# A change to a kernel

A Trainium2 kernel in raw Bass. Each change is traced through the code before it is run; then its result is given, and at the end why.

## The inputs

From the reference program:

~~~python
kernel_name = 'mk_flamingo_gated_d1_seqx_r8_8f1c74'
~~~

The reference program's inputs, by name, type and shape:

~~~text
x: float32 [64, 64, 128]
ctx_1024: float32 [64, 64, 128]
mask_BxS2_bk0: bool [64, 64]
g_xattn: float32 [1]
g_ffn: float32 [1]
L0_xattn_Wq: float32 [128, 1024]
L0_xattn_Wkv: float32 [128, 2048]
L0_xattn_Wout: float32 [1024, 128]
L0_xattn_bout: float32 [128]
L0_xattn_g_media: float32 [128]
L0_xattn_b_media: float32 [128]
L0_xattn_g_latent: float32 [128]
L0_xattn_b_latent: float32 [128]
L0_ffn_wqkv: float32 [2, 128, 1536]
L0_ffn_q_scale: float32 [2, 64]
L0_ffn_k_scale: float32 [2, 64]
L0_ffn_wo: float32 [2, 512, 128]
L0_ffn_ln_g: float32 [2, 128]
L0_ffn_ln_b: float32 [2, 128]
L0_ffn_w1: float32 [2, 128, 682]
L0_ffn_b1: float32 [2, 682]
L0_ffn_w2: float32 [2, 341, 128]
L0_ffn_b2: float32 [2, 128]
~~~

## The kernel

This version passes the check below. Parts that the changes do not touch are left out, as marked.

~~~python
import concourse.bass as bass
from concourse import mybir
from contextlib import ExitStack
fp32 = mybir.dt.float32
bf16 = mybir.dt.bfloat16
fp32r = mybir.dt.float32r
u8 = mybir.dt.uint8
ALU = mybir.AluOpType
ACT = mybir.ActivationFunctionType
AX = mybir.AxisListType
BATCH, SEQ, DIM = 64, 64, 128
P = 128
PAIRS = BATCH // 2
XH, DH = 16, 64
HPB = XH // 2
KEYS = 2 * SEQ
FH = 8
INNER = FH * DH
LAYERS = 2
HID = DIM * 4 * 2 // 3
HB = [(0, 128), (128, 128), (256, HID - 256)]
GROUP = 4
GROUPS = PAIRS // GROUP
EPS = 1e-5
NEG = -1e30
X_SCALE = DH ** -0.5
F_SCALE = 8.0
def valid(i, n):
    return not isinstance(i, int) or 0 <= i < n
def wait(eng, sem, value):
    if not isinstance(value, int) or value > 0:
        eng.wait_ge(sem, value)
def att_loop(eng, tile, base, n, lead_in):
    def need(sem, value):
        if not isinstance(value, int) or value > 0:
            eng.wait_ge(sem, base + value)
    for t in range(6):
        tile(need, t, t % 2)
    with eng.Fori(3, n // 2 - 1) as k:
        tile(need, k * 2, 0)
        tile(need, k * 2 + 1, 1)
    for t in range(n - 2, n + 4):
        lead_in(need, t - n)
        tile(need, t, t % 2)
def mlp_need(eng, base, base3):
    def need(sem, value, triple=False):
        if not isinstance(value, int) or value > 0:
            eng.wait_ge(sem, (base3 if triple else base) + value)
    return need
def mlp_loop(eng, group, need, n):
    group(need, 0, 0)
    group(need, 1, 1)
    with eng.Fori(1, n // 2 - 1) as k:
        group(need, k * 2, 0)
        group(need, k * 2 + 1, 1)
    for g in range(n - 2, n + 1):
        group(need, g, g % 2)
# ... lines 58 to 74 left out
def build(nc, x, ctx_t, mask, g_x, g_f, wq, wkv, wout, bout, g_media, b_media, g_latent, b_latent,
          wqkv, q_scale, k_scale, wo, ln_g, ln_b, w1, b1, w2, b2, ident_d, shift_d, causal_d,
          rot_d, out, pairs=PAIRS):
    groups = pairs // GROUP
    stack = ExitStack()
    with stack:
        stack.enter_context(nc.allow_non_contiguous_dma(reason="parameters that lie one to a partition"))
        def sb(name, shape, dt=fp32):
            return stack.enter_context(nc.sbuf_tensor(name, shape, dt))
        def sem(name):
            return stack.enter_context(nc.semaphore(name))
        NB = 2 * pairs
        XC = sb("XC", [P, BATCH, DIM])
        X1 = sb("X1", [P, pairs, DIM])
        Y = XC[:, 0:pairs, :]
        XS = XC[:, PAIRS:BATCH, :].rearrange("p (k a) d -> p k (a d)", k=4)
# ... lines 91 to 96 left out
        G = sb("G", [P, DIM])
# ... lines 98 to 101 left out
        mhb = sb("mhb", [P, NB])
        scratch = sb("scratch", [P, 8])
        lnp = sb("lnp", [P, 2 * LAYERS])
        ST = sb("ST", [P, 2, 2, 6])
        MX = sb("MX", [P, 2, 2, 2])
# ... lines 107 to 116 left out
        XN = sb("XN", [P, 2, 2, DIM])
        KN = sb("KN", [P, 2, 2, DIM])
        KXh = sb("KXh", [P, 2, 2, DIM], fp32r)
        KXl = sb("KXl", [P, 2, 2, DIM], fp32r)
        KT = sb("KT", [P, 2, 2, KEYS])
        QP = sb("QP", [P, 2, 2, XH, SEQ])
        YT = sb("YT", [P, 2, XH, 2, SEQ])
# ... lines 124 to 128 left out
        WT = YTf[:, 0:3 * XH * DH].rearrange("p (w c o) -> p w c o", w=3, o=DIM)
# ... lines 130 to 145 left out
        b2t = sb("b2t", [P, DIM])
# ... lines 147 to 164 left out
        FT = YTf[:, 0:1024].rearrange("p (c n) -> p c n", n=P)
        V = sb("V", [P, 2, 2, 4, DH])
# ... lines 167 to 173 left out
        MV = sb("MV", [P, GROUP, 2])
# ... lines 175 to 183 left out
        bank = [stack.enter_context(nc.psum_tensor(f"bank{i}", [P, 512], fp32)) for i in range(8)]
# ... lines 185 to 197 left out
        s_set = sem("vector_chain")
        s_pset = sem("rstd_ready")
        block = stack.enter_context(nc.Block())
        N_CONST = 8
        FIRST = min(12, NB)
        s_out = sem("output_stored")
        s_fin = sem("final_tile_ready")
        s_lw = sem("attention_weights_loaded")
        s_mw = sem("mlp_weights_loaded")
        s_A = sem("attention_phase_done")
        s_M = sem("mlp_phase_done")
        s_ready = sem("layer_input_tiles")
        s_rt = sem("rotary_tables_built")
        s_bn = sem("row_statistics")
        s_ws = sem("attention_weights_split")
        s_w1 = sem("mlp_weights_split")
        s_pm = sem("pool_constants")
        s_XN = sem("tokens_normalised")
        LW, MW = 5, 11
        RAW_FREE = 3 * PAIRS // 4
        @block.sync
        def _(sp):
            sp.dma_start(ident[:, :], ident_d).then_inc(s_id, 16)
            sp.dma_start(Wq[:, :], wq).then_inc(s_wq, 16)
            for i, r in enumerate((slice(0, FIRST), slice(FIRST, NB))):
                sp.dma_start(XC[0:SEQ, r, :], ctx_t[r].rearrange("b s d -> s b d")).then_inc(s_in[i], 16)
                sp.dma_start(XC[SEQ:P, r, :], x[r].rearrange("b s d -> s b d")).then_inc(s_in[i], 16)
                if i == 0:
                    sp.dma_start(Wkv[:, :], wkv).then_inc(s_wk, 16)
                    sp.dma_start(Wout[:, :, :], wout.rearrange("(c p) o -> p c o", p=P)).then_inc(s_wo_, 16)
            sp.dma_start(X1[:, :, :], x.rearrange("(t b) s d -> (b s) t d", b=2)).then_inc(s_xp, 16)
            def load_attention(lay):
                wl = wqkv[bass.ds(lay, 1)].rearrange("l p n -> (l p) n")
                sp.dma_start(Wraw, wl[:, 0:2 * INNER]).then_inc(s_lw, 16)
                sp.dma_start(Wqkv[:, :], wl[:, 2 * INNER:]).then_inc(s_lw, 16)
                sp.dma_start(Wo[:, :, :], wo[bass.ds(lay, 1)].rearrange("l (c p) o -> p (l c) o", p=P)).then_inc(s_lw, 16)
                sp.dma_start(qks[:, 0, :], q_scale[bass.ds(lay, 1), :].to_broadcast([P, DH])).then_inc(s_lw, 16)
                sp.dma_start(qks[:, 1, :], k_scale[bass.ds(lay, 1), :].to_broadcast([P, DH])).then_inc(s_lw, 16)
            def load_mlp(lay):
                sp.dma_start(W1raw, w1[bass.ds(lay, 1)].rearrange("l p n -> (l p) n")).then_inc(s_mw, 16)
                w2l = w2[bass.ds(lay, 1)].rearrange("l k o -> (l k) o")
                b1l = b1[bass.ds(lay, 1), :].rearrange("l k -> k l")
                for j, (h0, hn_) in enumerate(HB):
                    sp.dma_start(W2[0:hn_, j, :], w2l[h0:h0 + hn_, :]).then_inc(s_mw, 16)
                    sp.dma_start(b1a[0:hn_, j:j + 1], b1l[h0:h0 + hn_, :]).then_inc(s_mw, 16)
                    sp.dma_start(b1g[0:hn_, j:j + 1], b1l[HID + h0:HID + h0 + hn_, :]).then_inc(s_mw, 16)
                sp.dma_start(b2t[:, :], b2[bass.ds(lay, 1), :].to_broadcast([P, DIM])).then_inc(s_mw, 16)
            sp.wait_ge(s_XN, min(RAW_FREE, pairs))
            load_attention(0)
            sp.wait_ge(s_A, 1)
            load_mlp(0)
            with sp.Fori(1, LAYERS) as lay:
                sp.wait_ge(s_A, lay * 1 + 1)
                load_attention(lay)
                sp.wait_ge(s_M, lay * 1 + 1)
                load_mlp(lay)
            NST = 4
            for i in range(NST):
                q = pairs // NST
                sp.wait_ge(s_fin, i + 1)
                sp.dma_start(out.rearrange("(t b) s d -> (b s) t d", b=2)[:, i * q:(i + 1) * q, :],
                             Y[:, i * q:(i + 1) * q, :]).then_inc(s_out, 16)
            sp.wait_ge(s_out, 16 * NST)
        s_S, s_max, s_sub, s_exp = sem("scores"), sem("maxima"), sem("shifted"), sem("exps")
        s_sum, s_rec, s_pn = sem("sums"), sem("reciprocals"), sem("probs_normalised")
        s_PT, s_PTe = sem("probs_transposed"), sem("probsT_in_sbuf")
        s_Y, s_Ye = sem("mixed_keys"), sem("mixed_keys_in_sbuf")
        s_xb, s_xg, s_xv, s_xr = sem("x_biased"), sem("x1_aggr"), sem("x1_var_eps"), sem("x1_rstd")
        s_Q, s_Qe = sem("queries"), sem("queries_in_sbuf")
        s_KG, s_KN = sem("keys_scaled"), sem("keys_ready")
        s_PTl = sem("probsT_split")
        s_st, s_ag, s_v1, s_r1 = sem("x_stats"), sem("x_aggr"), sem("x_var_eps"), sem("x_rstd")
        s_v2, s_r2, s_r3 = sem("x_var2"), sem("x_rstd2"), sem("x_rstd_product")
        s_KXh = sem("keys_high")
        s_KT, s_KTe, s_KX = sem("keys_transposed"), sem("keysT_in_sbuf"), sem("keys_copied")
        s_OUT, s_xa, s_x1 = sem("cross_out"), sem("cross_out_added"), sem("x1_ready")
        S_BANK, Q_BANK, PT_BANK, Y_BANK, OUT_BANK, KT_BANK = (0, 1), (2, 3), 4, 5, 6, 7
        STEPS = 4 * pairs
        label = {"yc": "copied", "h": "hT_psum", "he": "hT_sbuf", "hl": "hT_low_part", "qk": "qk_psum",
                 "qs": "qk_sbuf", "sqd": "squares", "ssd": "norms2", "cl": "norms2_clipped",
                 "rnd": "inv_norms", "qnd": "qk_normed", "rad": "cos_part", "rbd": "sin_part",
                 "ad": "qk_rotated", "v": "v_psum", "ve": "v_sbuf", "f": "qkT_psum", "fe": "qkT_sbuf",
                 "s": "f_scores", "m": "f_max", "sb": "f_shifted", "e": "f_exp", "su": "f_sum",
                 "r": "f_rec", "pn": "f_probs", "pt": "f_probsT_psum", "pte": "f_probsT_sbuf",
                 "o": "f_outT_psum", "ote": "f_outT_sbuf", "wo": "f_proj", "res": "f_residual"}
        A = {k: sem(v) for k, v in label.items()}
        mnames = {"h": "m_shifted", "bs": "m_stats", "ba": "m_aggr", "ve": "m_var_eps", "rs": "m_rstd",
                  "hn": "m_normed", "t": "m_normedT", "te": "m_normedT_sbuf", "a": "m_up", "g": "m_gelu",
                  "u": "m_gated", "d": "m_down", "res": "m_residual",
                  "nh": "m_high_part", "nl": "m_low_part"}
        M = {k: sem(v) for k, v in mnames.items()}
        @block.tensor
        def _(pe):
            pe.wait_ge(s_id, 16)
            pe.wait_ge(s_wq, 16)
            for g in range(6):
                if g == 2:
                    pe.wait_ge(s_wk, 16)
                for i in range(4):
                    blk = 4 * (g % 2) + i
                    src = Wq if g < 2 else Wkv
                    c = (blk + (HPB if g >= 4 else 0)) * P
                    last = nc.tensor.transpose(bank[g][:, i * P:(i + 1) * P], src[:, c:c + P], ident[:, :])
                last.then_inc(s_tr, 1)
            for g in range(8):
                par, quad, isb = g // 2 % 2, g % 2, g // 4
                if g == 0:
                    pe.wait_ge(s_wta, 2)
                    pe.wait_ge(s_wtv, 2)
                if g == 4:
                    pe.wait_ge(s_wta, 3)
# ... lines 309 to 319 left out
            def keys_transposed(t, par):
                pe.wait_ge(s_KN, t + 1)
                wait(pe, s_KTe, t)
                for b in range(2):
                    last = nc.tensor.transpose(bank[KT_BANK][:, b * KEYS:(b + 1) * KEYS],
                                               KN[:, par, b, :], ident[:, :])
                last.then_inc(s_KT, 1)
            def queries(t, par, c):
                pe.wait_ge(s_KTe, t + 1)
                wait(pe, s_Qe, 4 * t + c - 1)
                for i in range(4):
                    last = nc.tensor.matmul(bank[Q_BANK[c % 2]][:, i * P:(i + 1) * P], Am[:, 4 * c + i, :],
                                            KT[:, par, :, SEQ:KEYS], start=True, stop=True)
                last.then_inc(s_Q, 1)
            def probs_transposed(n, uu):
                pe.wait_ge(s_pn, n + 1)
                wait(pe, s_PTl, n)
                for i in range(4):
                    last = nc.tensor.transpose(bank[PT_BANK][:, i * P:(i + 1) * P], Pr[:, uu, i, :], ident[:, :])
                last.then_inc(s_PT, 1)
# ... lines 340 to 352 left out
            def mixed(t, par, uu):
                n, b = 4 * t + uu, uu // 2
                pe.wait_ge(s_PTl, n + 1)
                pe.wait_ge(s_KX, t + 1)
                wait(pe, s_Ye, n)
                for k, (l, r) in enumerate(((KXh, PTh), (KXh, PTl), (KXl, PTh))):
                    last = nc.tensor.matmul(bank[Y_BANK][:, :], l[:, par, b, :], r[:, uu % 2, :],
                                            start=(k == 0), stop=(k == 2))
                last.then_inc(s_Y, 1)
            def cross_out(t, par, quarter):
                if quarter == 0:
                    pe.wait_ge(s_Ye, 4 * t + 4)
                    wait(pe, s_xa, t)
                for h in range(4 * quarter, 4 * quarter + 4):
                    last = nc.tensor.matmul(bank[OUT_BANK][:, 0:DIM], YT[:, par, h, :, :], Bm[:, h, :],
                                            start=(h == 0), stop=(h == XH - 1))
                if quarter == 3:
                    last.then_inc(s_OUT, 1)
# ... lines 371 to 380 left out
            def body(t0):
                for dt in range(2):
                    t = t0 + dt
                    par = dt
                    for uu in range(4):
                        tl, ul = (t, 0) if uu == 3 else (t - 1, uu + 1)
                        if valid(t, pairs):
                            scores(t, par, uu)
                        if valid(t - 2, pairs):
                            cross_out(t - 2, par, uu)
                        if valid(tl, pairs):
                            probs_transposed(4 * tl + ul, ul)
                        if uu == 3 and valid(t + 2, pairs):
                            keys_transposed(t + 2, par)
                        if valid(t + 1, pairs):
                            queries(t + 1, 1 - par, uu)
                        if valid(t - 1, pairs):
                            mixed(t - 1, 1 - par, uu)
# ... lines 399 to 404 left out
            def att_tile(need, t, p):
# ... lines 406 to 428 left out
                if valid(t - 3, pairs):
                    j = t - 3
                    need(A["pn"], j + 1)
                    need(A["res"], j)
                    for c in range(4):
                        last = nc.tensor.transpose(bank[7][:, c * P:(c + 1) * P], Pf[:, q, c, :, :], ident[:, :])
# ... lines 435 to 452 left out
                if valid(t - 3, pairs):
                    j = t - 3
                    need(A["pte"], j + 1)
                    need(A["fe"], min(j + 2, pairs) if isinstance(j, int) else j + 2)
                    need(A["ve"], j + 1)
                    nc.tensor.matmul(bank[3][:, 0:8], identb[:, :], identb[:, 0:8], start=True, stop=True)
# ... lines 459 to 466 left out
                if valid(t - 1, pairs):
                    j = t - 1
                    need(A["he"], min(j + 2, pairs) if isinstance(j, int) else j + 2)
                    wv = Wqkv[:, :].rearrange("p (c e d) -> p c e d", e=2, d=DH)
                    nc.tensor.matmul(bank[2][:, 0:8], identb[:, :], identb[:, 0:8], start=True, stop=True)
# ... lines 472 to 484 left out
            def mlp_shifted(need, g):
                if valid(g, groups):
                    need(M["hn"], g)
                    ytile = Y[:, bass.ds(g * GROUP, GROUP), :]
                    hb = bank[0][:, :].rearrange("p (t d) -> p t d", t=GROUP)
                    nc.tensor.matmul(hb[:, :, 0:64], ident[:, :], ytile[:, :, 0:64], start=True, stop=False,
                                     skip_group_check=True)
                    nc.tensor.matmul(hb[:, :, 64:P], shift[:, :], ytile[:, :, 64:P],
                                     start=False, stop=True, skip_group_check=True).then_inc(M["h"], 1)
            def mlp_transposed(need, g):
                if valid(g, groups):
                    need(M["hn"], g + 1)
                    need(M["te"], g)
                    for k in range(GROUP):
                        last = nc.tensor.transpose(bank[1][:, k * P:(k + 1) * P], hn[:, k, :], ident[:, :])
                    last.then_inc(M["t"], 1)
            def mlp_group(need, g, p):
                if valid(g, groups):
                    need(M["nl"], g + 1)
                    for k, (h0, hw) in enumerate(HB):
                        need(M["u"], 3 * g + k - 2, True)
                        if k == 0:
                            need(M["res"], g - 1)
                        for o, bk in ((0, 2 + k), (HID, 5 + k)):
                            for m, (l, r) in enumerate(((W1h, nTh), (W1h, nTl), (W1l, nTh))):
# ... lines 510 to 512 left out
                mlp_transposed(need, g + 1)
                if valid(g - 1, groups):
                    j = g - 1
                    need(M["res"], j)
                    need(M["u"], 3 * min(g, groups - 1) + 1 if isinstance(g, int) else 3 * g + 1, True)
                    if isinstance(g, int) and g == groups:
                        need(M["u"], 3 * groups, True)
                    for k in range(GROUP):
                        for c, (h0, hw) in enumerate(HB):
# ... lines 522 to 526 left out
            with pe.Fori(0, LAYERS) as lay:
                li = lay * pairs
                gi = lay * groups
                gi3 = lay * (3 * groups)
                pe.wait_ge(s_lw, lay * (16 * LW) + 16 * LW)
                pe.wait_ge(s_ws, lay * 2 + 2)
                pe.wait_ge(s_M, lay * 1 + 1)
                need = mlp_need(pe, gi, gi3)
                def lead_in(att_need, late):
                    if late == 0:
                        att_need(A["qs"], pairs)
                        mlp_shifted(need, 0)
                    if late == 2:
                        mlp_transposed(need, 0)
                        mlp_shifted(need, 1)
# ... lines 542 to 544 left out
                pe.wait_ge(s_A, lay * 1 + 2)
                mlp_loop(pe, mlp_group, need, groups)
        @block.scalar
        def _(act):
# ... lines 549 to 576 left out
            def keysT_out(t, par):
                act.wait_ge(s_KT, t + 1)
                wait(act, s_S, 4 * (t - 1))
                wait(act, s_Q, 4 * (t - 1))
                kb = bank[KT_BANK][:, 0:2 * KEYS]
                act.activation(KT[:, par, :, :], kb, ACT.Copy).then_inc(s_KTe, 1)
            def queries_out(t, par, c):
                act.wait_ge(s_Q, 4 * t + c + 1)
                wait(act, s_S, 4 * (t - 1))
                src = bank[Q_BANK[c % 2]][:, :].rearrange("p (h b q) -> p b h q", h=4, b=2)
                act.activation(QP[:, par, :, 4 * c:4 * c + 4, :], src, ACT.Copy).then_inc(s_Qe, 1)
            def probsT_out(n, uu):
                act.wait_ge(s_PT, n + 1)
                wait(act, s_Y, n - 1)
                act.activation(PTh[:, uu % 2, :], bank[PT_BANK][:, :], ACT.Copy).then_inc(s_PTe, 1)
            def keys_high(t, par):
                act.wait_ge(s_KN, t + 1)
                wait(act, s_Y, 4 * (t - 1))
                act.activation(KXh[:, par, :, :], KN[:, par, :, :], ACT.Copy).then_inc(s_KXh, 1)
            def exps(n, uu):
                act.wait_ge(s_sub, n + 1)
                act.activation(Pr[:, uu, :, :], Pr[:, uu, :, :], ACT.Exp, scale=X_SCALE).then_inc(s_exp, 1)
            def mixed_out(t, par, uu):
                b, half = uu // 2, uu % 2
                act.wait_ge(s_Y, 4 * t + uu + 1)
                wait(act, s_OUT, t - 1)
                src = bank[Y_BANK][:, :].rearrange("p (h q) -> p h q", q=SEQ)
                act.activation(YT[:, par, 8 * half:8 * half + 8, b, :], src, ACT.Copy).then_inc(s_Ye, 1)
# ... lines 605 to 607 left out
            keysT_out(1, 1)
            def body(t0):
                for dt in range(2):
                    t = t0 + dt
                    par = dt
                    for uu in range(4):
                        tl, ul = (t, 0) if uu == 3 else (t - 1, uu + 1)
                        if uu == 0 and valid(t, pairs):
                            keys_high(t, par)
                        if valid(tl, pairs):
                            probsT_out(4 * tl + ul, ul)
                        if valid(t, pairs):
                            exps(4 * t + uu, uu)
                        if uu == 3 and valid(t + 2, pairs):
                            keysT_out(t + 2, par)
                        if valid(t + 1, pairs):
                            queries_out(t + 1, 1 - par, uu)
                        if valid(t - 1, pairs):
                            mixed_out(t - 1, 1 - par, uu)
            body(0)
            with act.Fori(1, pairs // 2 - 2) as k:
                body(k * 2)
            body(pairs - 4)
            body(pairs - 2)
            act.wait_ge(s_lw, 16 * LW)
            act.activation(Wh[:, :], Wraw, ACT.Copy).then_inc(s_ws, 1)
            body(pairs)
            def att_tile(need, t, p):
                q = 1 - p
                if valid(t, pairs):
                    need(A["h"], t + 1)
                    need(A["v"], t - 1)
                    act.activation(hTh[:, p, :], bank[2][:, 0:P], ACT.Copy)
                    act.activation(hT[:, p, :], bank[2][:, 0:P], ACT.Copy).then_inc(A["he"], 1)
                if valid(t - 2, pairs):
                    j = t - 2
                    need(A["f"], j + 1)
                    need(A["s"], j)
                    act.activation(FT[:, 0:4, :], bank[3][:, :], ACT.Copy)
                    act.activation(FT[:, 4:8, :], bank[4][:, :], ACT.Copy).then_inc(A["fe"], 1)
                if valid(t, pairs):
                    need(A["qk"], t + 1)
                    need(A["ssd"], t)
                    act.activation(sq[:, 0:8, :], bank[0][:, :], ACT.Square)
                    act.activation(sq[:, 8:16, :], bank[1][:, :], ACT.Square).then_inc(A["sqd"], 1)
                if valid(t - 3, pairs):
                    j = t - 3
                    need(A["pt"], j + 1)
                    need(A["o"], j)
                    act.activation(PTf[:, :, :], bank[7][:, :], ACT.Copy).then_inc(A["pte"], 1)
                if valid(t, pairs):
                    need(A["qnd"], t - 1)
                    act.activation(qs[:, p, 0, :, :], bank[0][:, :], ACT.Copy)
                    act.activation(qs[:, p, 1, :, :], bank[1][:, :], ACT.Copy).then_inc(A["qs"], 1)
                if valid(t, pairs) and valid(t + 1, pairs):
                    need(s_ready, t + 2)
                    copy_tile(t + 1, 1 - p)
                if valid(t - 3, pairs):
                    j = t - 3
                    need(A["o"], j + 1)
                    need(A["wo"], j)
                    act.activation(OTf[0:64, :, :], bank[3][0:64, :], ACT.Copy)
                    act.activation(OTf[64:P, :, :], bank[4][64:P, :], ACT.Copy).then_inc(A["ote"], 1)
                if valid(t - 2, pairs):
                    j = t - 2
                    need(A["sb"], j + 1)
                    act.activation(Pf[:, p, :, :, :], Pf[:, p, :, :, :], ACT.Exp, scale=F_SCALE).then_inc(A["e"], 1)
                if valid(t - 1, pairs):
                    j = t - 1
                    need(A["v"], j + 1)
                    need(A["o"], j - 1)
                    act.activation(V[:, q, :, :, :], bank[2][:, :], ACT.Copy).then_inc(A["ve"], 1)
            def copy_tile(t, p):
                act.activation(yc[:, p, :], Y[:, bass.ds(t, 1), :].rearrange("p o d -> p (o d)"),
                               ACT.Copy).then_inc(A["yc"], 1)
            def mlp_transposed_out(need, g):
                if valid(g, groups):
                    need(M["t"], g + 1)
                    need(M["nl"], g)
                    act.activation(nT[:, :], bank[1][:, :], ACT.Identity, bias=lnb[:, 0:1],
                                   scale=lng[:, 0:1]).then_inc(M["te"], 1)
            def mlp_group(need, g, p):
                if valid(g, groups):
                    for k, (h0, hw) in enumerate(HB):
                        need(M["a"], 3 * g + k + 1, True)
                        need(M["u"], 3 * g + k - 2, True)
                        act.activation(ge[0:hw, k, :], bank[5 + k][0:hw, :], ACT.Gelu,
                                       bias=b1g[0:hw, k:k + 1]).then_inc(M["g"], 1)
                mlp_transposed_out(need, g + 1)
            def mlp_weights_high(lay):
                act.wait_ge(s_mw, lay * (16 * MW) + 16 * MW)
                act.activation(W1h[:, :], W1raw, ACT.Copy).then_inc(s_w1, 1)
            def layer(lay):
                need = mlp_need(act, lay * groups, lay * (3 * groups))
                def lead_in(att_need, late):
                    if late == -1:
                        mlp_weights_high(lay)
                    if late == 2:
                        act.wait_ge(s_rt, lay * 2 + 2)
                        mlp_transposed_out(need, 0)
                act.wait_ge(s_ready, lay * pairs + 1)
                copy_tile(0, 0)
                att_loop(act, att_tile, lay * pairs, pairs, lead_in)
                mlp_loop(act, mlp_group, need, groups)
            with act.Fori(0, LAYERS) as lay:
                layer(lay)
        @block.vector
        def _(dve):
            def row_stats(t, par):
                dve.bn_stats(ST[:, par, 0, :], XC[:, bass.ds(2 * t, 1), :])
                dve.bn_stats(ST[:, par, 1, :], XC[:, bass.ds(2 * t + 1, 1), :]).then_inc(s_st, 1)
                dve.wait_ge(s_st, t + 1)
                dve.memset(scratch[:, 5:6], 0.0)
                for b in range(2):
                    last = dve.bn_aggr(MX[:, par, b, :], ST[:, par, b, :])
                last.then_inc(s_ag, 1)
                dve.wait_ge(s_ag, t + 1)
                dve.tensor_scalar(V1[:, par, :], MX[:, par, :, 1], EPS, None, ALU.add).then_inc(s_v1, 1)
            def second_variance(t, par):
                dve.wait_ge(s_r1, t + 1)
                dve.tensor_tensor(V2[:, par, :], R1[:, par, :], R1[:, par, :], ALU.mult).then_inc(s_v2, 1)
                dve.wait_ge(s_v2, 3 * t + 1)
                dve.tensor_tensor(V2[:, par, :], V2[:, par, :], MX[:, par, :, 1], ALU.mult).then_inc(s_v2, 1)
                dve.wait_ge(s_v2, 3 * t + 2)
                dve.tensor_scalar(V2[:, par, :], V2[:, par, :], EPS, None, ALU.add).then_inc(s_v2, 1)
            def latents_rstd(t, par):
                dve.wait_ge(s_r2, t + 1)
                dve.tensor_tensor(R1[SEQ:P, par, :], R1[SEQ:P, par, :], R2[SEQ:P, par, :],
                                  ALU.mult).then_inc(s_r3, 1)
            def normalise(t, par):
                dve.wait_ge(s_r3, t + 1)
                wait(dve, s_KG, t - 1)
                for b in range(2):
                    bb = bass.ds(2 * t + b, 1)
                    last = dve.tensor_scalar(XN[:, par, b, :], XC[:, bb, :].rearrange("p o d -> p (o d)"),
                                             MX[:, par, b, 0:1], R1[:, par, b:b + 1], ALU.subtract, ALU.mult)
                last.then_inc(s_XN, 1)
            def softmax_first(n, uu):
                dve.wait_ge(s_S, n + 1)
                sv = bank[S_BANK[uu % 2]][:, :].rearrange("p (h k) -> p h k", h=4)
                dve.tensor_reduce(mx[:, uu, :], sv, AX.X, ALU.max).then_inc(s_max, 1)
                dve.wait_ge(s_max, n + 1)
                wait(dve, s_PT, n - 3)
                dve.tensor_tensor(Pr[:, uu, :, :], sv, mx[:, uu, :, None].to_broadcast([P, 4, KEYS]),
                                  ALU.subtract).then_inc(s_sub, 1)
            def softmax_second(n, uu):
                dve.wait_ge(s_exp, n + 1)
                dve.tensor_reduce(sm[:, uu, :], Pr[:, uu, :, :], AX.X, ALU.add).then_inc(s_sum, 1)
                dve.wait_ge(s_sum, n + 1)
                dve.reciprocal(rc[:, uu, :], sm[:, uu, :]).then_inc(s_rec, 1)
            def add_cross(t):
                dve.wait_ge(s_OUT, t + 1)
                dve.wait_ge(s_xb, t + 1)
                x1 = X1[:, bass.ds(t, 1), :].rearrange("p o d -> p (o d)")
                dve.scalar_tensor_tensor(x1, bank[OUT_BANK][:, 0:DIM], tg[:, 0:1], x1,
                                         ALU.mult, ALU.add).then_inc(s_xa, 1)
            def x1_stats(t):
                dve.wait_ge(s_xa, t + 1)
                dve.memset(scratch[:, 5:6], 0.0)
                dve.bn_stats(ST1[:, :], X1[:, bass.ds(t, 1), :]).then_inc(s_bn, 1)
                dve.wait_ge(s_bn, t + 1)
                dve.memset(scratch[:, 5:6], 0.0)
                dve.bn_aggr(MX1[:, :], ST1[:, :]).then_inc(s_xg, 1)
                dve.wait_ge(s_xg, t + 1)
                dve.tensor_scalar(VX1[:, :], MX1[:, 1:2], EPS, None, ALU.add).then_inc(s_xv, 1)
            def x1_normalise(t):
                dve.wait_ge(s_xr, t + 1)
                dve.tensor_scalar(Y[:, bass.ds(t, 1), :].rearrange("p o d -> p (o d)"),
                                  X1[:, bass.ds(t, 1), :].rearrange("p o d -> p (o d)"),
                                  MX1[:, 0:1], RX1[:, :], ALU.subtract, ALU.mult).then_inc(s_ready, 1)
            def probsT_split(n, uu):
                dve.wait_ge(s_PTe, n + 1)
                wait(dve, s_Y, n - 1)
                dve.tensor_tensor(PTl[:, uu % 2, :], bank[PT_BANK][:, :], PTh[:, uu % 2, :].bitcast(fp32),
                                  ALU.subtract).then_inc(s_PTl, 1)
            dve.memset(ones_row[:, :], 1.0)
            dve.wait_ge(s_in[0], 32)
            for t in range(3):
                row_stats(t, t % 2) if t < 2 else None
            for t in range(2):
                second_variance(t, t)
            for g in (1, 3, 5):
                dve.wait_ge(s_tr, g + 1)
                dve.tensor_copy(WT[:, g // 2, 4:8, :], bank[g][:, :]).then_inc(s_wtv, 1)
            for t in range(2):
                latents_rstd(t, t)
                normalise(t, t)
            row_stats(2, 0)
            for g in (1, 3):
                dve.wait_ge(s_pa, g + 1)
                dve.tensor_copy(Am[:, 8 + g // 2:16:2, :], bank[g][:, :]).then_inc(s_av, 1)
            for g in (1, 3):
                dve.wait_ge(s_pb, g + 1)
                dve.tensor_copy(Bm[:, 8 + g // 2:16:2, :], bank[4 + g][:, :]).then_inc(s_bv, 1)
            second_variance(2, 0)
            dve.wait_ge(s_tanh, 1)
            dve.wait_ge(s_ctab, 16 * N_CONST)
            dve.tensor_scalar(bout_t[:, :], bout_t[:, :], tg[:, 0:1], None, ALU.mult).then_inc(s_set, 1)
            def body(t0):
                for dt in range(2):
                    t = t0 + dt
                    par = dt
                    for uu in range(4):
                        tl, ul = (t, 0) if uu == 3 else (t - 1, uu + 1)
                        t1, u1 = (t, uu - 1) if uu >= 1 else (t - 1, 3)
                        if valid(t, pairs):
                            softmax_first(4 * t + uu, uu)
                        if valid(t1, pairs):
                            softmax_second(4 * t1 + u1, u1)
                        if valid(tl, pairs):
                            probsT_split(4 * tl + ul, ul)
                        if uu == 3 and valid(t - 2, pairs):
                            add_cross(t - 2)
                            x1_stats(t - 2)
                        if uu == 1 and valid(t - 3, pairs):
                            x1_normalise(t - 3)
                        if uu == 0 and valid(t + 2, pairs):
                            latents_rstd(t + 2, par)
                        if uu == 0 and valid(t + 3, pairs):
                            row_stats(t + 3, 1 - par)
                        if uu == 0 and valid(t + 2, pairs):
                            normalise(t + 2, par)
                        if uu == 2 and valid(t + 3, pairs):
                            second_variance(t + 3, 1 - par)
            body(0)
            dve.wait_ge(s_in[1], 32)
            dve.wait_ge(s_xp, 16)
            body(2)
            with dve.Fori(2, pairs // 2 - 2) as k:
                body(k * 2)
            body(pairs - 4)
            body(pairs - 2)
            body(pairs)
            body(pairs + 2)
            dve.wait_ge(s_xa, pairs)
            dve.memset(scratch[:, 1:2], 0.0).then_inc(s_A, 1)
            dve.memset(scratch[:, 2:3], 0.0).then_inc(s_M, 1)
            def att_tile(need, t, p):
                q = 1 - p
                if valid(t, pairs):
                    need(A["he"], t + 1)
                    need(A["qk"], t - 1)
                    dve.tensor_tensor(hTl[:, p, :], hT[:, p, :], hTh[:, p, :].bitcast(fp32),
                                      ALU.subtract).then_inc(A["hl"], 1)
                if valid(t - 4, pairs):
                    j = t - 4
                    need(A["wo"], j + 1)
                    y = Y[:, bass.ds(t - 4, 1), :].rearrange("p o d -> p (o d)")
                    dve.tensor_tensor(y, bank[7][:, 0:DIM], y, ALU.add).then_inc(A["res"], 1)
                if valid(t - 1, pairs):
                    j = t - 1
                    need(A["rnd"], j + 1)
                    need(A["qs"], j + 1)
                    need(A["rad"], j)
                    dve.tensor_tensor(qn[:, 0, :, :], qs[:, q, 0, :, :],
                                      rn[:, q, 0:8, None].to_broadcast([P, FH, DH]), ALU.mult)
                    dve.tensor_tensor(qn[:, 1, :, :], qs[:, q, 1, :, :],
                                      rn[:, q, 8:16, None].to_broadcast([P, FH, DH]),
                                      ALU.mult).then_inc(A["qnd"], 1)
                    need(A["qnd"], j + 1)
                    need(A["f"], j)
                    for o, s_ in ((0, 32), (32, 0)):
                        last = dve.tensor_tensor(rb[:, :, :, o:o + 32], qn[:, :, :, s_:s_ + 32],
                                                 RT2[:, :, None, o:o + 32].to_broadcast([P, 2, FH, 32]), ALU.mult)
                    last.then_inc(A["rbd"], 1)
                if valid(t, pairs):
                    need(A["sqd"], t + 1)
                    dve.tensor_reduce(ss[:, p, :], sq[:, :, :], AX.X, ALU.add).then_inc(A["ssd"], 1)
                    need(A["ssd"], t + 1)
                    dve.tensor_scalar(ss[:, p, :], ss[:, p, :], 1e-24, None, ALU.max).then_inc(A["cl"], 1)
                if valid(t - 2, pairs):
                    j = t - 2
                    need(A["s"], j + 1)
                    need(A["pt"], j - 1)
                    for e in range(2):
                        sv = bank[5 + e][:, 0:256].rearrange("p (c k) -> p c k", c=4)
                        last = dve.tensor_reduce(fm[:, p, :, e], sv, AX.X, ALU.max)
                    last.then_inc(A["m"], 1)
                    need(A["m"], j + 1)
                    for e in range(2):
                        sv = bank[5 + e][:, 0:256].rearrange("p (c k) -> p c k", c=4)
                        last = dve.tensor_tensor(Pf[:, p, :, e, :], sv,
                                                 fm[:, p, :, e:e + 1].to_broadcast([P, 4, SEQ]), ALU.subtract)
                    last.then_inc(A["sb"], 1)
                if valid(t - 1, pairs):
                    j = t - 1
                    need(A["rad"], j + 1)
                    need(A["rbd"], j + 1)
                    dve.tensor_tensor(rb[:, :, :, :], rb[:, :, :, :], ra[:, :, :, :], ALU.add).then_inc(A["ad"], 1)
                if valid(t - 2, pairs):
                    j = t - 2
                    need(A["e"], j + 1)
                    dve.tensor_reduce(fs[:, p, :, :], Pf[:, p, :, :, :], AX.X, ALU.add).then_inc(A["su"], 1)
                    need(A["su"], j + 1)
                    dve.reciprocal(fr[:, p, :, :], fs[:, p, :, :]).then_inc(A["r"], 1)
            def mlp_stats(need, g):
                if valid(g, groups):
                    need(M["h"], g + 1)
                    hb = bank[0][:, :].rearrange("p (t d) -> p t d", t=GROUP)
                    for k in range(GROUP):
                        last = dve.bn_stats(ST2[:, k, :], hb[:, k, :])
                    last.then_inc(M["bs"], 1)
                    need(M["bs"], g + 1)
                    dve.memset(scratch[:, 0:1], 0.0)
                    for k in range(GROUP):
                        last = dve.bn_aggr(MV[:, k, :], ST2[:, k, :])
                    last.then_inc(M["ba"], 1)
                    need(M["ba"], g + 1)
                    dve.tensor_scalar(ve[:, :], MV[:, :, 1], EPS, None, ALU.add).then_inc(M["ve"], 1)
            def mlp_normed(need, g):
                if valid(g, groups):
                    need(M["rs"], g + 1)
                    need(M["t"], g)
                    hb = bank[0][:, :].rearrange("p (t d) -> p t d", t=GROUP)
                    for k in range(GROUP):
                        last = dve.tensor_scalar(hn[:, k, :], hb[:, k, :], MV[:, k, 0:1], rs[:, k:k + 1],
                                                 ALU.subtract, ALU.mult)
                    last.then_inc(M["hn"], 1)
            def mlp_split(need, g):
                if valid(g, groups):
                    need(M["te"], g + 1)
                    need(M["a"], 3 * g, True)
                    dve.tensor_copy(nTh[:, :], nT[:, :]).then_inc(M["nh"], 1)
                    need(M["nh"], g + 1)
                    dve.tensor_tensor(nTl[:, :], nT[:, :], nTh[:, :].bitcast(fp32),
                                      ALU.subtract).then_inc(M["nl"], 1)
            def mlp_group(need, g, p):
                if valid(g, groups):
                    for k, (h0, hw) in enumerate(HB):
                        need(M["g"], 3 * g + k + 1, True)
                        need(M["d"], g - 1)
                        dve.scalar_tensor_tensor(u[0:hw, p, k, :], bank[2 + k][0:hw, :], b1a[0:hw, k:k + 1],
                                                 ge[0:hw, k, :], ALU.add, ALU.mult).then_inc(M["u"], 1)
                        if k == 0:
                            mlp_normed(need, g + 1)
                mlp_split(need, g + 1)
                if valid(g - 1, groups):
                    j = g - 1
                    need(M["d"], j + 1)
                    y = Y[:, bass.ds((g - 1) * GROUP, GROUP), :]
                    dve.tensor_tensor(y, bank[2][:, :].rearrange("p (t d) -> p t d", t=GROUP), y,
                                      ALU.add).then_inc(M["res"], 1)
                if valid(g - 1, groups):
                    need(M["res"], j + 1)
                    dve.tensor_tensor(y, y, b2t[:, None, :].to_broadcast([P, GROUP, DIM]), ALU.add).then_inc(s_ready, GROUP)
                mlp_stats(need, g + 2)
            with dve.Fori(0, LAYERS) as lay:
                li = lay * pairs
                gi = lay * groups
                gi3 = lay * (3 * groups)
                dve.wait_ge(s_lw, lay * (16 * LW) + 16 * LW)
                dve.tensor_tensor(RT1[:, :, :], rot[:, 0:2, :], qks[:, :, :], ALU.mult)
                for o, s_ in ((0, 32), (32, 0)):
                    last = dve.tensor_tensor(RT2[:, :, o:o + 32], rot[:, 2:4, o:o + 32], qks[:, :, s_:s_ + 32], ALU.mult)
                last.then_inc(s_rt, 1)
                dve.wait_ge(s_rt, lay * 2 + 1)
                dve.wait_ge(s_pm, 2)
                dve.wait_ge(s_M, lay * 1 + 1)
                dve.memset(scratch[:, 3:4], 0.0)
                dve.tensor_copy(lng[:, :], lnp[:, bass.ds(lay, 1)])
                dve.tensor_copy(lnb[:, :], lnp[:, bass.ds(lay + LAYERS, 1)]).then_inc(s_rt, 1)
                need = mlp_need(dve, gi, gi3)
                def lead_in(att_need, late):
                    if late == 0:
                        mlp_stats(need, 0)
                    if late == 1:
                        mlp_normed(need, 0)
                    if late == 3:
                        mlp_split(need, 0)
                        mlp_stats(need, 1)
                att_loop(dve, att_tile, li, pairs, lead_in)
                dve.wait_ge(A["res"], li + pairs)
                dve.memset(scratch[:, 1:2], 0.0).then_inc(s_A, 1)
                dve.wait_ge(s_mw, lay * (16 * MW) + 16 * MW)
                dve.memset(scratch[:, 3:4], 0.0)
                mlp_loop(dve, mlp_group, need, groups)
                dve.wait_ge(M["res"], gi + groups)
                dve.memset(scratch[:, 2:3], 0.0).then_inc(s_M, 1)
            dve.wait_ge(s_ready, (LAYERS + 1) * pairs)
            q = pairs // 4
            for c in range(4):
                r = slice(c * q, (c + 1) * q)
                dve.scalar_tensor_tensor(Y[:, r, :], Y[:, r, :], tg[:, 1:2], X1[:, r, :],
                                         ALU.mult, ALU.add).then_inc(s_fin, 1)
        @block.gpsimd
        def _(pool):
            pool.memset(mhb[:, :], -0.5).then_inc(s_pm, 1)
            pool.wait_ge(s_pm, 1)
            def rows_rstd(t, par):
                pool.wait_ge(s_v1, t + 1)
                pool.tensor_tensor(R1[:, par, :], V1[:, par, :], mhb[:, 0:2], ALU.pow).then_inc(s_r1, 1)
            def rows_rstd2(t, par):
                pool.wait_ge(s_v2, 3 * t + 3)
                pool.tensor_tensor(R2[:, par, :], V2[:, par, :], mhb[:, 0:2], ALU.pow).then_inc(s_r2, 1)
            def scale_keys(t, par):
                pool.wait_ge(s_XN, t + 1)
                wait(pool, s_KT, t - 1)
                wait(pool, s_KX, t - 1)
                pool.tensor_tensor(KN[:, par, :, :], XN[:, par, :, :], G[:, None, :].to_broadcast([P, 2, DIM]),
                                   ALU.mult).then_inc(s_KG, 1)
                pool.wait_ge(s_KG, t + 1)
                pool.tensor_tensor(KN[:, par, :, :], KN[:, par, :, :], Bt[:, None, :].to_broadcast([P, 2, DIM]),
                                   ALU.add).then_inc(s_KN, 1)
            def keys_low(t, par):
                pool.wait_ge(s_KXh, t + 1)
                pool.tensor_tensor(KXl[:, par, :, :], KN[:, par, :, :], KXh[:, par, :, :].bitcast(fp32),
                                   ALU.subtract).then_inc(s_KX, 1)
            def add_bias(t):
                x1 = X1[:, bass.ds(t, 1), :].rearrange("p o d -> p (o d)")
                pool.tensor_tensor(x1, x1, bout_t[:, :], ALU.add).then_inc(s_xb, 1)
            def x1_rstd(t):
                pool.wait_ge(s_xv, t + 1)
                pool.tensor_tensor(RX1[:, :], VX1[:, :], mhb[:, 0:1], ALU.pow).then_inc(s_xr, 1)
            def attention_weights_low(lay):
                pool.wait_ge(s_ws, lay * 2 + 1)
                pool.tensor_tensor(Wl[:, :], Wraw, Wh[:, :].bitcast(fp32), ALU.subtract).then_inc(s_ws, 1)
            def mlp_weights_low(lay):
                pool.wait_ge(s_w1, lay * 2 + 1)
                pool.tensor_tensor(W1l[:, :], W1raw, W1h[:, :].bitcast(fp32), ALU.subtract).then_inc(s_w1, 1)
            pool.wait_ge(s_msk, 16)
            pool.tensor_scalar(mask_row[:, :, :], mask_u8[:, :, :], NEG, 0.0, ALU.mult, ALU.add).then_inc(s_mr, 1)
            rows_rstd(0, 0)
            rows_rstd(1, 1)
            rows_rstd2(0, 0)
            rows_rstd2(1, 1)
            pool.wait_ge(s_gb, 64)
            scale_keys(0, 0)
            scale_keys(1, 1)
            rows_rstd(2, 0)
            pool.wait_ge(s_ctab, 16 * N_CONST)
            pool.tensor_copy(lnp[:, :], yc[:, 0, 0:2 * LAYERS]).then_inc(s_pm, 1)
            rows_rstd2(2, 0)
            def body(t0):
                for dt in range(2):
                    t = t0 + dt
                    par = dt
                    for uu in range(4):
                        n = 4 * t + uu
                        if uu == 0 and valid(t + 3, pairs):
                            rows_rstd(t + 3, 1 - par)
                        if uu == 1 and valid(t, pairs):
                            keys_low(t, par)
                        if uu == 1 and valid(t + 2, pairs):
                            scale_keys(t + 2, par)
                        if uu == 3 and valid(t + 3, pairs):
                            rows_rstd2(t + 3, 1 - par)
                        if uu == 2 and valid(t - 2, pairs):
                            add_bias(t - 2)
                        if valid(t, pairs):
                            pool.wait_ge(s_rec, n + 1)
                            pool.tensor_tensor(Pr[:, uu, :, :], Pr[:, uu, :, :],
                                               rc[:, uu, :, None].to_broadcast([P, 4, KEYS]), ALU.mult).then_inc(s_pn, 1)
                        if uu == 3 and valid(t - 2, pairs):
                            x1_rstd(t - 2)
            body(0)
# ... lines 1063 to 1070 left out
            def att_tile(need, t, p):
                q = 1 - p
                if valid(t - 3, pairs):
                    j = t - 3
                    need(A["r"], j + 1)
                    pool.tensor_tensor(Pf[:, q, :, :, :], Pf[:, q, :, :, :],
                                       fr[:, q, :, :, None].to_broadcast([P, 4, 2, SEQ]), ALU.mult).then_inc(A["pn"], 1)
                if valid(t - 1, pairs):
                    j = t - 1
                    need(A["qnd"], j + 1)
                    need(A["ad"], j)
                    pool.tensor_tensor(ra[:, :, :, :], qn[:, :, :, :],
                                       RT1[:, :, None, :].to_broadcast([P, 2, FH, DH]), ALU.mult).then_inc(A["rad"], 1)
                if valid(t, pairs):
                    need(A["cl"], t + 1)
                    pool.tensor_tensor(rn[:, p, :], ss[:, p, :], mhb[:, 0:16], ALU.pow).then_inc(A["rnd"], 1)
            def mlp_rstd(need, g):
                if valid(g, groups):
                    need(M["ve"], g + 1)
                    pool.tensor_tensor(rs[:, :], ve[:, :], mhb[:, 0:GROUP], ALU.pow).then_inc(M["rs"], 1)
            def mlp_group(need, g, p):
                mlp_rstd(need, g + 2)
            def layer(lay):
                pool.wait_ge(s_M, lay * 1 + 1)
                pool.wait_ge(s_rt, lay * 2 + 2)
                pool.tensor_tensor(scratch[:, 4:5], mhb[:, 0:1], mhb[:, 0:1], ALU.add)
                need = mlp_need(pool, lay * groups, lay * (3 * groups))
                def lead_in(att_need, late):
                    if late == 0:
                        mlp_weights_low(lay)
                    if late == 1:
                        mlp_rstd(need, 0)
                att_loop(pool, att_tile, lay * pairs, pairs, lead_in)
                mlp_rstd(need, 1)
                mlp_loop(pool, mlp_group, need, groups)
            with pool.Fori(0, LAYERS - 1) as lay:
                layer(lay)
                pool.wait_ge(s_lw, lay * (16 * LW) + 32 * LW)
                pool.tensor_tensor(scratch[:, 4:5], mhb[:, 0:1], mhb[:, 0:1], ALU.add)
                pool.tensor_copy(Wh[:, :], Wraw).then_inc(s_ws, 1)
                attention_weights_low(lay + 1)
# ... lines 1112 to 1132 left out
_INS = ["x", "ctx_1024", "mask_BxS2_bk0", "g_xattn", "g_ffn", "L0_xattn_Wq", "L0_xattn_Wkv",
# ... lines 1134 to 1137 left out
def kernel(**inputs):
# ... lines 1139 to 1143 left out
    for name, a in [(n, inputs[n]) for n in _INS] + list(zip(("ident", "shift", "causal", "rot"), tables())):
        a = np.ascontiguousarray(a)
        arrays[f"in_{name}"] = a
        args.append(nc.dram_tensor(f"in_{name}", a.shape, mybir.dt.from_np(a.dtype), kind="ExternalInput").ap())
    shape = (BATCH, SEQ, DIM)
    args.append(nc.dram_tensor("out", shape, fp32, kind="ExternalOutput").ap())
# ... lines 1150 to 1153 left out
~~~

## The check

Each version is built for the chip and then run in the instruction-level simulator with its race detector on. The run must end, and the outputs must be finite and agree with the reference within bounds. A version can fail by a data race, a semaphore race, a deadlock, NaN or inf, wrong values, a read of memory that it has not written, or a refusal by the build. The simulator fills memory that was never written with NaN and refuses most reads of bytes that still belong to an earlier tile. The race detector takes semaphore waits and drains, with what follows from them, as order. Queue order serves between TensorE's matmuls and transposes, except in the row-tile case below; on another engine it does not order a compute instruction's write after an earlier compute instruction's read, whatever the distance. It also counts as data races, when nothing orders them, two engines on one PSUM bank and 32-partition quadrant, reads included; two matmuls from different row tiles of one tiling mode into one bank and quadrant; and two Pool instructions in which different Q7 cores both read or both write the same 16 partitions, the cores being counted from each operand's start partition. A wait on an engine's compute instruction covers its earlier compute instructions. Most reads of SBUF or PSUM bytes last written under another tensor's name are refused, padding included.

## Change 1, to the kernel above

~~~diff
--- before.py
+++ after.py
@@ -250,6 +250,7 @@
                 sp.wait_ge(s_A, lay * 1 + 1)
                 load_attention(lay)
                 sp.wait_ge(s_M, lay * 1 + 1)
+                sp.wait_ge(s_ready, lay * pairs + pairs)
                 load_mlp(lay)
             NST = 4
             for i in range(NST):
@@ -660,7 +661,8 @@
                     act.activation(qs[:, p, 0, :, :], bank[0][:, :], ACT.Copy)
                     act.activation(qs[:, p, 1, :, :], bank[1][:, :], ACT.Copy).then_inc(A["qs"], 1)
                 if valid(t, pairs) and valid(t + 1, pairs):
-                    need(s_ready, t + 2)
+                    if isinstance(t, int) and t == 0:
+                        need(s_ready, pairs)
                     copy_tile(t + 1, 1 - p)
                 if valid(t - 3, pairs):
                     j = t - 3
@@ -818,6 +820,9 @@
                             probsT_split(4 * tl + ul, ul)
                         if uu == 3 and valid(t - 2, pairs):
                             add_cross(t - 2)
+                            if isinstance(t, int) and t - 2 == pairs - 1:
+                                dve.wait_ge(s_xa, pairs)
+                                dve.memset(scratch[:, 2:3], 0.0).then_inc(s_M, 1)
                             x1_stats(t - 2)
                         if uu == 1 and valid(t - 3, pairs):
                             x1_normalise(t - 3)
@@ -841,7 +846,6 @@
             body(pairs + 2)
             dve.wait_ge(s_xa, pairs)
             dve.memset(scratch[:, 1:2], 0.0).then_inc(s_A, 1)
-            dve.memset(scratch[:, 2:3], 0.0).then_inc(s_M, 1)
             def att_tile(need, t, p):
                 q = 1 - p
                 if valid(t, pairs):
@@ -949,6 +953,8 @@
                                       ALU.add).then_inc(M["res"], 1)
                 if valid(g - 1, groups):
                     need(M["res"], j + 1)
+                    if isinstance(g, int) and g == groups:
+                        dve.memset(scratch[:, 2:3], 0.0).then_inc(s_M, 1)
                     dve.tensor_tensor(y, y, b2t[:, None, :].to_broadcast([P, GROUP, DIM]), ALU.add).then_inc(s_ready, GROUP)
                 mlp_stats(need, g + 2)
             with dve.Fori(0, LAYERS) as lay:
@@ -981,8 +987,6 @@
                 dve.wait_ge(s_mw, lay * (16 * MW) + 16 * MW)
                 dve.memset(scratch[:, 3:4], 0.0)
                 mlp_loop(dve, mlp_group, need, groups)
-                dve.wait_ge(M["res"], gi + groups)
-                dve.memset(scratch[:, 2:3], 0.0).then_inc(s_M, 1)
             dve.wait_ge(s_ready, (LAYERS + 1) * pairs)
             q = pairs // 4
             for c in range(4):
~~~

### Trace

1. Hunks in order.
 - SP: an extra wait `s_ready >= lay * pairs + pairs` before `load_mlp(lay)`.
 - ACT `att_tile`: the per-tile wait `need(s_ready, t + 2)` becomes one `need(s_ready, pairs)` at t = 0; the reads of Y follow.
 - DVE `body`: after `add_cross(pairs - 1)`, a wait on s_xa, a memset of scratch column 2 and an s_M increment.
 - DVE: the old memset and s_M increment after the bodies go.
 - DVE `mlp_group`: at g == groups, the memset and s_M increment stand before the last b2t add.
 - DVE layer tail: `dve.wait_ge(M["res"], gi + groups)` and its memset go.

2. SP wait. The cross phase gives s_ready 32 increments, and each layer gives 8 groups of 4, so 32 more. The loop has only lay = 1, so SP waits for s_M >= 2 and s_ready >= 64, which is the end of layer 0. Does it protect `b2t`? Its last layer-0 reader is the add that carries `.then_inc(s_ready, GROUP)`, and 64 needs the eighth. That add needs nothing of `load_mlp(1)`, so no cycle forms.

3. ACT wait. `att_loop` calls `tile(need, 0, 0)` with an integer, so the wait is emitted once per layer: 32 in layer 0, 64 in layer 1. Tile 0 keeps `act.wait_ge(s_ready, lay * pairs + 1)`. Tiles 1, 16 and 31 are copied after the full wait on the same queue, which covers every write of Y. Could it deadlock? In layer 0, `x1_normalise(31)` is at t = 34 in `body(pairs + 2)`; it needs s_xr from Pool, whose `x1_rstd(31)` comes in its cross body, and nothing from ACT attention. In layer 1, DVE's last add needs M["d"], fed by MLP work that ACT has already issued. No cycle.

4. How often does the first s_M fire? t - 2 == 31 means t = 33: `body(pairs)`, dt = 1, uu = 3. The dynamic loop's t is not an integer, and other bodies miss 33. So s_M becomes 1 once. At g == groups = 8, the final unrolled MLP call increments once per layer: 2, then 3. These match PE and Pool waits of 1 and 2, and SP's 2.

5. What can start early in layer 0? PE waits for s_M >= 1 and then writes banks. Bank 6's last DVE read is `add_cross(31)`, followed by `dve.wait_ge(s_xa, pairs)` before the memset. Softmax and split reads of banks 0, 1 and 4 are earlier DVE work, covered by that memset. ACT's Y_BANK read precedes s_Ye, then cross_out, then s_xa. The Trainium skill's PSUM page requires a guard by bank and quadrant; these waits give it.

6. Which DVE work remains after that s_M? `x1_stats(31)` and `x1_normalise(31)`, on X1, ST1, MX1, VX1, RX1 and Y; `x1_normalise(30)` is at uu = 1, before it. ACT can now write hT and sq sooner, but Pr and mx consumers are already ordered. The tile declarations for ST1 and some attention buffers are left out; the printed code shows no overlap. Pool also waits for s_rt >= 2, issued after all cross work on DVE. s_A keeps its place after the normalisations.

7. Layer 1 start. Before its memset DVE executes `need(M["res"], j + 1)` with j = 7, so gi + 8: exactly the removed wait. Bank 2's residual read is complete, and gelu reads of banks 5 to 7 precede M["u"] and hence M["d"]. Remaining is only the b2t add, using Y and b2t. PE reads no Y until `mlp_shifted`, late in attention, where res waits already cover group 0.

8. Does DVE's layer-1 residual on Y race with the late add? It waits for A["wo"], which needs A["ote"], issued by ACT at t = 3, after its wait for 64. So that add is ordered before the residual by semaphores. The closing `dve.wait_ge(s_ready, (LAYERS + 1) * pairs)` at 96 covers layer 1's last add before the final read of Y.

9. Added instructions. Both memsets write fp32 SBUF scratch column 2, legal on DVE. DVE's own s_M waits separate layer 0's write from the first, and layer 1's from the second. Pool uses column 4 and `x1_stats` column 5, so no bytes meet. `x1_stats` retains its own s_xa wait.

10. The riskiest access is SP's overwrite of b2t after the earlier s_M; the new wait at 64 closes it. The early PSUM writes are closed by s_xa and M["res"]. Hidden aliases remain a small risk. Forecast: the version passes.

Verdict before the run: it passes the check (chance of passing: 90 in 100).

### Result

The version passed the check.

## Why change 1 passed

A near version failed with a data race:

~~~text
RaceCondition: Single-core race (core 0)
WRITE(b2t) without proper synchronization with prior op READ(b2t) which is DVE instruction #1916, but this WRITE is only synchronized with DVE instructions through #1915. The current op is SDMA packets on HWDGE queue of SP (qSPDynamicHW) engines 0,1,2,3,4,5,6,7,8,9,10,11,12,13,14,15 (#40 on engine 0).
Prior Instruction I-5324 : DVE TensorTensor out=[dt.float32@XC_set+3584:[[8192, 128], [1, 512]]] in=[dt.float32@XC_set+3584:[[8192, 128], [1, 512]], dt.float32@b2t_set:[[128, 128], [0, 4], [1, 128]]] op=AluOpType.add  update:S[layer_input_tiles]+=4
[cut]
~~~

From that version to this one:

~~~diff
--- before.py
+++ after.py
@@ -251,4 +251,5 @@
                 load_attention(lay)
                 sp.wait_ge(s_M, lay * 1 + 1)
+                sp.wait_ge(s_ready, lay * pairs + pairs)
                 load_mlp(lay)
             NST = 4
~~~

The weak place is `b2t`. This change puts the s_M increment in front of the add that reads `b2t` at g == groups, so `sp.wait_ge(s_M, lay * 1 + 1)` no longer covers that last read before `load_mlp(lay)` overwrites the buffer.

What keeps it right is `sp.wait_ge(s_ready, lay * pairs + pairs)`. SP's loop has one trip, lay = 1, so the value is 64: 32 from the cross phase plus 8 groups of 4 in layer 0. The eighth step of 4 comes from the group-7 add itself, so the DMA cannot start before that read has completed.

The near version lacks exactly this line. Its message names the pair: WRITE(b2t) on SP's queue against DVE #1916, the add at `XC_set+3584` (28 * 128, so tiles 28 to 31, group 7) that updates `layer_input_tiles` by 4. The DMA is ordered only through DVE #1915, likely the memset carrying s_M. Before the change the increment stood after the whole `mlp_loop`, so the s_M wait covered the add.

The deciding rule, from the check and the message: a semaphore wait on a compute instruction's increment covers that instruction and that engine's earlier compute instructions, not later ones.

On a chip. No chip run of this version is shown, and a pass in the simulator leaves that open.

The trace in hindsight. The forecast was right. Step 2 decided it: it names the last reader of `b2t`, counts 32 + 32 = 64, and shows that 64 needs the eighth add. Recounted, the other numbers hold: the first s_M at t = 33, s_M reaching 1, 2 and 3, ACT waits of 32 and 64, `gi + 8`, and the closing 96. 

Step 6 leaves the declarations of ST1 and some attention buffers open, since those lines are left out; the simulator pass settles in the simulator that no such alias races. Step 5's claim on banks rests partly on PE lines not printed, and it held.

To carry over. When a completion increment is moved ahead of an instruction, list each buffer that instruction still reads, and check that any DMA overwriting it is still ordered after that read, for example by a wait on a semaphore the instruction itself increments, counted to that increment.
